# A change to a kernel

A Trainium2 kernel in raw Bass. Each change is traced through the code before it is run; then its result is given, and at the end why.

## The inputs

The reference program's inputs, by name, type and shape:

~~~text
x: float32 [32, 32, 256]
cond_2048: float32 [32, 256]
L0_cond_W_ih: float32 [256, 768]
L0_cond_W_hh: float32 [256, 768]
L0_cond_b_ih: float32 [768]
L0_cond_b_hh: float32 [768]
L0_attn_Wq: float32 [2048, 256]
L0_attn_Wk: float32 [2048, 256]
L0_attn_Wv: float32 [2048, 256]
L0_attn_Wo: float32 [256, 2048]
L0_attn_bo: float32 [256]
L0_cond2_b: float32 [256]
L0_ffn_router_w: float32 [8, 256]
L0_ffn_w1: float32 [8, 256, 128]
L0_ffn_w2: float32 [8, 256, 128]
L0_ffn_w3: float32 [8, 128, 256]
~~~

## The kernel

This version passes the check below. Parts that the changes do not touch are left out, as marked.

~~~python
from contextlib import ExitStack
import concourse.bass as bass
from concourse import mybir
F32 = mybir.dt.float32
F16 = mybir.dt.float16
U32 = mybir.dt.uint32
ALU = mybir.AluOpType
ACT = mybir.ActivationFunctionType
AX = mybir.AxisListType
P = 128
BATCH, STEPS, DIM = 32, 32, 256
TOKENS = BATCH * STEPS
KC = DIM // P
HEADS, HEAD_DIM = 32, 64
HALF = HEAD_DIM // 2
PER_GROUP = P // HALF
GROUPS = HEADS // PER_GROUP
CB = 4
CW = DIM // CB
TILE_B = P // STEPS
TILES = TOKENS // P
BH = BATCH // 2
TH = TOKENS // 2
TILES_H = TILES // 2
HP = PER_GROUP // 2
VW = PER_GROUP * HEAD_DIM
EXPERTS, FF = 8, 128
CH_GROUPS = DIM // CB
QUARTERS = 4
QB = BATCH // QUARTERS
QT = TOKENS // QUARTERS
QTILES = QT // P
SPLIT = 256.0
QKV_COLS = KC * 3 * DIM
WO_COLS = HP * DIM
W1_COLS = EXPERTS * KC * FF
W3_COLS = EXPERTS * DIM
RW_COLS = KC * EXPERTS
W1_AT, W2_AT, W3_AT = 0, W1_COLS, 2 * W1_COLS
QKV_AT = W3_AT + W3_COLS
WO_AT = QKV_AT + QKV_COLS
RW_AT = WO_AT + WO_COLS
SPLIT_COLS = RW_AT + RW_COLS
A_LOOPS = STEPS // 2
SPLIT_STEP = SPLIT_COLS // A_LOOPS
assert SPLIT_STEP * A_LOOPS == SPLIT_COLS
ROT = 6
TAB_MASK = ROT * STEPS
TAB_IDENT = TAB_MASK + STEPS
TAB_IOTA = TAB_IDENT + P
TAB_COLS = TAB_IOTA + EXPERTS
def block_kernel(nc: bass.Bass, x_t, h0, w_ih, w_hh, gate_bias, w_first, w_qkv, w_o, bo, tables, w_conv, conv_b, out):
    ctx = ExitStack()
    with ctx:
        def sb(name, shape, dt=F32):
            return ctx.enter_context(nc.sbuf_tensor(name, shape, dt))
        def pb(name, shape):
            return ctx.enter_context(nc.psum_tensor(name, shape, F32))
        def sem(name):
            return ctx.enter_context(nc.semaphore(name))
        ps_s = pb("ps_s", [P, 2, 512])
        ps_qk = pb("ps_qk", [P, 4, 512])
        ps_o = pb("ps_o", [P, 2, 512])
        xT = sb("xT", [P, KC, STEPS + 2, BATCH])
        x2 = sb("x2", [P, KC, BATCH, STEPS])
# ... lines 66 to 99 left out
        conv_raw = w_gru[:, :, :, :, :].rearrange("p a k c g -> p (a k c g)")[:, 0:CH_GROUPS * STEPS]\
            .rearrange("p (g t) -> p g t", g=CH_GROUPS)
        conv_w = xT[:, :, :, :].rearrange("p k t b -> p (k t b)")[:, 0:CH_GROUPS * STEPS].bitcast(F16)\
            .rearrange("p (g t n) -> p g t n", g=CH_GROUPS, n=2)
        conv_bd = k_bd[:, :, :, :, :].rearrange("p a b h t -> p (a b h t)").bitcast(F16)\
# ... lines 105 to 116 left out
        logits = sb("logits", [P, TILES, EXPERTS])
        top = sb("top", [P, TILES, 8])
        top_at = sb("top_at", [P, TILES, 8], U32)
        top_f = sb("top_f", [P, TILES, 8])
        route = sb("route", [P, TILES, 4])
        pick = sb("pick", [P, TILES, 3, EXPERTS])
# ... lines 123 to 125 left out
        iota = tab[:, TAB_IOTA:TAB_IOTA + EXPERTS]
        def qkv_w(w, kind, k):
            a = QKV_AT + (k * 3 + kind) * DIM
            return w[:, a:a + DIM]
        def over(table, n):
            return table.rearrange("p (o t) -> p o t", o=1).broadcast_to([P, n, STEPS])
# ... lines 132 to 157 left out
        x2_updated = sem("x2_updated")
# ... lines 159 to 167 left out
        scored = sem("scored")
# ... lines 169 to 175 left out
        prob_turned = sem("prob_turned")
        attended = sem("attended")
        o_headed = sem("o_headed")
        o_split = sem("o_split")
        o_projected = sem("o_projected")
        conv_loaded = sem("conv_loaded")
        conv_w_headed = sem("conv_w_headed")
        conv_w_split = sem("conv_w_split")
        conv_bd_act = sem("conv_bd_act")
        conv_bd_pool = sem("conv_bd_pool")
        x_turned = sem("x_turned")
        x_headed = sem("x_headed")
        x_split = sem("x_split")
        convolved = sem("convolved")
        y_turned = sem("y_turned")
        y_headed = sem("y_headed")
        y_split = sem("y_split")
        routed = sem("routed")
        residual_turned = sem("residual_turned")
        residual_ready = sem("residual_ready")
        top_found = sem("top_found")
        top_cast = sem("top_cast")
        margin_ready = sem("margin_ready")
        odds_ready = sem("odds_ready")
        shares_ready = sem("shares_ready")
        picks_ready = sem("picks_ready")
        gates_summed = sem("gates_summed")
        expanded = sem("expanded")
        silu_ready = sem("silu_ready")
        hidden_ready = sem("hidden_ready")
        hidden_headed = sem("hidden_headed")
        hidden_split = sem("hidden_split")
        contracted = sem("contracted")
        combined = sem("combined")
        stored = sem("stored")
        block = ctx.enter_context(nc.Block())
        @block.sync
        def _(sp):
# ... lines 214 to 223 left out
            sp.wait_ge(gates_ready, STEPS)
            sp.dma_start(conv_raw, w_conv).then_inc(conv_loaded, 16)
            with sp.Fori(1, GROUPS - 1) as j:
                sp.wait_ge(v_w_ready, j)
# ... lines 228 to 237 left out
        def _(pe):
            def three(ps, a_hi, a_lo, b_hi, b_lo, first, last):
                pe.matmul(ps, a_lo, b_hi, start=first, stop=False)
                pe.matmul(ps, a_hi, b_lo, start=False, stop=False)
                return pe.matmul(ps, a_hi, b_hi, start=False, stop=last)
# ... lines 243 to 291 left out
            def score(g, half):
                pe.wait_ge(k_spread, g * 2 + (half + 1))
                pe.wait_ge(qk_rotated, g * 4 + (2 * half + 2))
                for tile in range(TILES_H):
                    for part in range(2):
                        for b in range(TILE_B):
                            seq = half * BH + tile * TILE_B + b
                            mm = pe.matmul(ps_s[STEPS * b:STEPS * (b + 1), half, tile * P:(tile + 1) * P],
                                           q_s[:, part, seq, :], k_bd[:, part, seq, :, :],
                                           start=(part == 0), stop=(part == 1), skip_group_check=True)
                mm.then_inc(scored, 1)
            def attend(g, par, half, banks_free):
                pe.wait_ge(prob_turned, g * 2 + (half + 1))
# ... lines 305 to 317 left out
            def project_o(g):
                for m in range(KC):
                    for half in range(2):
                        for hp in range(HP):
                            at = WO_AT + hp * DIM + m * P
                            mm = three(ps_qk[:, 2 * m + half, :], w_hi[:, at:at + P], w_lo[:, at:at + P],
                                       o_hi[:, hp, half * TH:(half + 1) * TH], o_lo[:, hp, half * TH:(half + 1) * TH],
                                       hp == 0, hp == HP - 1)
                        mm.then_inc(o_projected, 1)
            def group(g, par, first=False, last=False):
                score(g, 0)
                score(g, 1)
                if not first:
                    pe.wait_ge(o_split, g * 4)
                    pe.wait_ge(o_w_ready, g)
                    pe.wait_ge(qk_products, g * 4 + 4)
                    project_o(g - 1)
                if not last:
                    pe.wait_ge(qk_w_ready, g + 1)
                    pe.wait_ge(x2_updated, g * 4 + 4)
                    project_qk(g + 1, 0)
                    pe.wait_ge(v_w_ready, g + 1)
                    project_v(g + 1)
                    project_qk(g + 1, 1)
                attend(g, par, 0, g * 4 + (4 if last else 8))
                attend(g, par, 1, None)
# ... lines 344 to 352 left out
            group(GROUPS - 1, (GROUPS - 1) % 2, last=True)
            pe.wait_ge(o_split, 4 * GROUPS)
            pe.wait_ge(x2_updated, 4 * GROUPS)
            pe.wait_ge(o_w_ready, GROUPS)
            project_o(GROUPS - 1)
            def turn_residual(tiles):
                for tile in tiles:
                    bank = (ps_s, ps_o)[tile // TILES_H]
                    at = tile % TILES_H * DIM
                    for m in range(KC):
                        a, b = divmod(at + m * P, 512)
                        mm = pe.matmul(bank[:, a, b:b + P], x2[:, m, tile * TILE_B:(tile + 1) * TILE_B, :], ident,
                                       start=True, stop=True)
                mm.then_inc(residual_turned, 1)
            def convolve(m):
                pe.wait_ge(x_split, m + 1)
                for d in range(STEPS):
                    w = conv_bd[:, m * STEPS + d].rearrange("p c t n -> p (c t) n")
                    cols = slice(d * BATCH, (d + 1) * BATCH)
                    a, b = divmod(d * BATCH, 512)
                    mm = three(ps_qk[:, 2 * m + a, b:b + BATCH], w[:, :, 0], w[:, :, 1],
                               xc_hi[:, m, cols], xc_lo[:, m, cols], True, True)
                mm.then_inc(convolved, 1)
            def expand(n, e):
                for i, at in enumerate((W1_AT, W2_AT)):
                    for k in range(KC):
                        a = at + (e * KC + k) * FF
                        mm = three(ps_s[:, e % 2, i * QT:(i + 1) * QT], w_hi[:, a:a + FF], w_lo[:, a:a + FF],
                                   y_hi[:, k, bass.ds(n * QT, QT)], y_lo[:, k, bass.ds(n * QT, QT)], k == 0, k == KC - 1)
                mm.then_inc(expanded, 1)
            def contract(e):
                a = W3_AT + e * DIM
                for q in range(QTILES):
                    mm = three(ps_o[:, e % 2, q * DIM:(q + 1) * DIM],
                               hid_hi[:, e % 2, q * P:(q + 1) * P], hid_lo[:, e % 2, q * P:(q + 1) * P],
                               w_hi[:, a:a + DIM], w_lo[:, a:a + DIM], True, True)
                mm.then_inc(contracted, 1)
            pe.wait_ge(consts_loaded, 48)
            pe.wait_ge(x2_updated, 4 * GROUPS + 4)
            turn_residual(range(TILES_H))
            pe.wait_ge(conv_bd_act, 1)
            pe.wait_ge(conv_bd_pool, 2)
            convolve(0)
            turn_residual(range(TILES_H, TILES))
            convolve(1)
            pe.wait_ge(y_split, KC)
            for tile in range(TILES):
                for k in range(KC):
                    a = RW_AT + k * EXPERTS
                    mm = three(ps_qk[:, 0, tile * EXPERTS:(tile + 1) * EXPERTS],
                               y_hi[:, k, tile * P:(tile + 1) * P], y_lo[:, k, tile * P:(tile + 1) * P],
                               w_hi[:, a:a + EXPERTS], w_lo[:, a:a + EXPERTS], k == 0, k == KC - 1)
            mm.then_inc(routed, 1)
            pe.wait_ge(residual_ready, 2)
            def experts(n, first=False):
                for e in range(EXPERTS):
                    if not (first and e < 2):
                        pe.wait_ge(hidden_ready, n * EXPERTS + (e - 1))
                    expand(n, e)
                    if not (first and e < 2):
                        pe.wait_ge(hidden_split, n * EXPERTS + (e - 1))
                        if not (first and e < 4):
                            pe.wait_ge(combined, n * EXPERTS + (e - 3))
                        contract((e - 2) % EXPERTS)
# ... lines 417 to 425 left out
        def _(act):
            act.wait_ge(bias_zeroed, 1)
            for row in (0, 32):
                act.dma_start(bias_raw[row:row + 2, :, :], gate_bias).then_inc(bias_loaded, 16)
            nc.scalar.preload_act_table(ACT.Exp)
            act.wait_ge(gru_loaded, 64)
            act.wait_ge(consts_loaded, 48)
            with act.Fori(0, A_LOOPS) as i:
                for u in range(2):
                    t = i * 2 + u
                    act.wait_ge(gates_ready, t + 1)
                    nc.scalar.activation(rz[:, :], ps_o[:, u, CW:3 * CW], ACT.Tanh, scale=0.5).then_inc(rz_ready, 1)
                    act.wait_ge(cand_summed, t + 1)
                    nc.scalar.activation(cand[:, 2, :], cand[:, 1, :], ACT.Tanh).then_inc(cand_ready, 1)
            for m in range(KC):
                nc.scalar.activation(x2[:, m, :, :], xT[:, m, 0:STEPS, :].rearrange("p t b -> p b t"), ACT.Identity,
                                     bias=bo_s[:, m:m + 1]).then_inc(x2_updated, 2)
            def spread_k(j, half):
                act.wait_ge(qk_rotated, j * 4 + (2 * half + 2))
                for h in range(PER_GROUP):
                    rows = slice(HALF * h, HALF * (h + 1))
                    last = nc.scalar.copy(k_bd[rows, :, half * BH:(half + 1) * BH, h, :],
                                          k_s[rows, :, half * BH:(half + 1) * BH, :])
                last.then_inc(k_spread, 1)
            def exponent(g, half):
                act.wait_ge(shifted, g * 2 + (half + 1))
                nc.scalar.activation(prob[:, half, :, :], soft[:, half, :, :], ACT.Exp).then_inc(exp_ready, 1)
            def head_o(g, n):
                act.wait_ge(attended, g * 4 + (n + 1))
                half, hp = n // 2, n % 2
                nc.scalar.copy(o_hi[:, hp, half * TH:(half + 1) * TH], ps_o[:, hp, :]).then_inc(o_headed, 1)
            def take_v(j, par):
                for n in range(TILES // 2):
                    act.wait_ge(v_projected, j * 4 + (n + 1))
                    nc.scalar.copy(v_s[:, par, 2 * n:2 * n + 2, :], ps_o[:, n % 2, :]).then_inc(v_ready, 1)
            act.wait_ge(k_diag_zeroed, 2)
            take_v(0, 0)
            spread_k(0, 0)
            spread_k(0, 1)
            def group(g, par, last=False):
                exponent(g, 0)
                exponent(g, 1)
                if not last:
                    take_v(g + 1, 1 - par)
                    spread_k(g + 1, 0)
                for n in range(3):
                    head_o(g, n)
                if not last:
                    spread_k(g + 1, 1)
                head_o(g, 3)
            group(0, 0)
            with act.Fori(0, (GROUPS - 2) // 2) as i:
                for par in range(2):
                    group(i * 2 + (par + 1), 1 - par)
            exponent(GROUPS - 1, 0)
            exponent(GROUPS - 1, 1)
            act.wait_ge(conv_w_split, 1)
            for c in range(2):
                rows = slice(STEPS * c, STEPS * (c + 1))
                last = nc.scalar.copy(conv_bd[rows, :, c], conv_w[rows, :, :, :])
            last.then_inc(conv_bd_act, 1)
            for n in range(4):
                head_o(GROUPS - 1, n)
            nc.scalar.preload_act_table(ACT.Silu)
            for m in range(KC):
                act.wait_ge(x_turned, m + 1)
                nc.scalar.copy(xc_hi[:, m, :].rearrange("p (c b) -> p b c", b=BATCH), x_turned_f[:, m]).then_inc(x_headed, 1)
            for half in range(2):
                act.wait_ge(residual_turned, half + 1)
                bank = (ps_s, ps_o)[half]
                nc.scalar.copy(out_f[:, half * TILES_H:(half + 1) * TILES_H, :].rearrange("p n c -> p (n c)"),
                               bank[:, :, :].rearrange("p a c -> p (a c)")).then_inc(residual_ready, 1)
            for m in range(KC):
                act.wait_ge(y_turned, m + 1)
                nc.scalar.activation(y_hi[:, m, :], y_turned_f[:, m].rearrange("p b t -> p (b t)"), ACT.Identity,
                                     bias=conv_bs[:, m:m + 1]).then_inc(y_headed, 1)
            act.wait_ge(margin_ready, 1)
            nc.scalar.activation(route[:, :, 1:2], route[:, :, 0:1], ACT.Tanh, scale=0.5 / SPLIT).then_inc(odds_ready, 1)
            def silu(n, e, first):
                act.wait_ge(expanded, n * EXPERTS + (e + 1))
                if not (first and e < 2):
                    act.wait_ge(hidden_ready, n * EXPERTS + (e - 1))
                nc.scalar.activation(gate_f[:, e % 2, :], ps_s[:, e % 2, 0:QT], ACT.Silu, scale=1.0 / SPLIT)\
                    .then_inc(silu_ready, 1)
            def head_hidden(n, e, first):
                act.wait_ge(hidden_ready, n * EXPERTS + (e + 1))
                if not (first and e < 2):
                    act.wait_ge(contracted, n * EXPERTS + (e - 1))
                nc.scalar.copy(hid_hi[:, e % 2, :], hid_f[:, e % 2, :]).then_inc(hidden_headed, 1)
            def quarter(n, first=False):
                for e in range(EXPERTS):
                    silu(n, e, first)
                    head_hidden(n, e, first)
            quarter(0, first=True)
            with act.Fori(1, QUARTERS) as n:
                quarter(n)
        @block.vector
        def _(dve):
            nc.vector.memset(bias_raw[:, :, :], 0.0).then_inc(bias_zeroed, 1)
            nc.vector.memset(ones16[:, :], 1.0).then_inc(bias_ready, 1)
            nc.vector.memset(k_bd[:, 0, :, :, :], 0.0).then_inc(k_diag_zeroed, 1)
# ... lines 527 to 529 left out
            dve.wait_ge(bias_ready, 2)
            nc.vector.tensor_tensor(bias16[32:64, :, :], bias_raw[32:64, :, :], bias16[32:64, :, :], ALU.subtract)\
                .then_inc(bias_ready, 1)
            dve.wait_ge(gru_loaded, 64)
            nc.vector.transpose(stateT[:, 1, :, :].rearrange("p e b -> p (e b)"), state[:, :]).then_inc(state_ready, 1)
            with dve.Fori(0, A_LOOPS) as i:
                for u in range(2):
# ... lines 537 to 543 left out
                    nc.vector.scalar_tensor_tensor(cand[:, 1, :], cand[:, 0, :], 0.5, ps_o[:, u, 0:CW], ALU.mult, ALU.add)\
                        .then_inc(cand_summed, 1)
                    nc.vector.tensor_scalar(blend[:, 1, :], z, 0.5, 0.5, ALU.mult, ALU.add).then_inc(z_ready, 1)
                    dve.wait_ge(z_ready, t + 1)
                    nc.vector.tensor_tensor(blend[:, 2, :], blend[:, 1, :], state[:, :], ALU.mult).then_inc(blend_ready, 1)
                    dve.wait_ge(cand_ready, t + 1)
                    nc.vector.tensor_tensor(blend[:, 3, :], cand[:, 2, :], blend[:, 0, :], ALU.mult).then_inc(blend_ready, 1)
                    dve.wait_ge(blend_ready, t * 2 + 2)
                    nc.vector.tensor_tensor(state[:, :], blend[:, 3, :], blend[:, 2, :], ALU.add).then_inc(state_new, 1)
                    dve.wait_ge(hs_saved, t + 1)
                    dve.wait_ge(state_new, t + 1)
                    nc.vector.transpose(stateT[:, u, :, :].rearrange("p e b -> p (e b)"), state[:, :]).then_inc(state_ready, 1)
            def rotate(j, half, pair):
                n = 2 * half + pair
                dve.wait_ge(qk_projected, j * 4 + (n + 1))
                if isinstance(j, int) and j == 0:
                    if n >= 2:
                        dve.wait_ge(qk_rotated, n - 1)
                else:
                    dve.wait_ge(qk_rotated, j * 4 + (n - 1))
                cos, sin, neg = rot[3 * pair:3 * pair + 3]
                src = ps_qk[:, 2 * pair:2 * pair + 2, :].rearrange("p a (b t) -> p a b t", b=BH)
                into = prods[:, pair, :, :].rearrange("p n (a b t) -> p n a b t", a=2, b=BH)
                nc.vector.tensor_tensor(into[:, 0].rearrange("p a b t -> p (a b) t"), src.rearrange("p a b t -> p (a b) t"),
                                        over(cos, 2 * BH), ALU.mult)
                nc.vector.tensor_tensor(into[:, 1, 0], src[:, 1], over(neg, BH), ALU.mult)
                nc.vector.tensor_tensor(into[:, 1, 1], src[:, 0], over(sin, BH), ALU.mult).then_inc(qk_products, 1)
            rows = TILES_H * PER_GROUP
            def wide(a, half):
                return stats[:, half, a, :].rearrange("p (r o) -> p r o", o=1).broadcast_to([P, rows, STEPS])
            def softmax_front(g, half):
                dve.wait_ge(scored, g * 2 + (half + 1))
                nc.vector.tensor_tensor(soft[:, half, :, :], ps_s[:, half, :].rearrange("p (r t) -> p r t", t=STEPS),
                                        over(mask, rows), ALU.add).then_inc(masked, 1)
                dve.wait_ge(masked, g * 2 + (half + 1))
                nc.vector.tensor_reduce(stats[:, half, 0, :], soft[:, half, :, :], AX.X, ALU.max).then_inc(max_ready, 1)
                dve.wait_ge(max_ready, g * 2 + (half + 1))
                nc.vector.tensor_tensor(soft[:, half, :, :], soft[:, half, :, :], wide(0, half), ALU.subtract)\
                    .then_inc(shifted, 1)
            dve.wait_ge(pool_set, 1)
            def softmax_back(g, half):
                dve.wait_ge(exp_ready, g * 2 + (half + 1))
                nc.vector.tensor_reduce(stats[:, half, 1, :], prob[:, half, :, :], AX.X, ALU.add).then_inc(sum_ready, 1)
                dve.wait_ge(sum_ready, g * 2 + (half + 1))
                nc.vector.reciprocal(stats[:, half, 2, :], stats[:, half, 1, :]).then_inc(rsum_ready, 1)
                dve.wait_ge(rsum_ready, g * 2 + (half + 1))
                nc.vector.tensor_tensor(soft[:, half, :, :], prob[:, half, :, :], wide(2, half), ALU.mult)\
                    .then_inc(prob_ready, 1)
                dve.wait_ge(prob_ready, g * 2 + (half + 1))
                for b in range(TILE_B):
                    part = slice(STEPS * b, STEPS * (b + 1))
                    last = nc.vector.transpose(p_bd[part, half, :, STEPS * b:STEPS * (b + 1)], soft[part, half, :, :])
                last.then_inc(prob_turned, 1)
            def tail_o(g, n):
                half, hp = n // 2, n % 2
                dve.wait_ge(o_headed, g * 4 + (n + 1))
                cols = slice(half * TH, (half + 1) * TH)
                nc.vector.tensor_tensor(o_lo[:, hp, cols], ps_o[:, hp, :], o_hi[:, hp, cols], ALU.subtract)\
                    .then_inc(o_split, 1)
            def add_o(g):
                dve.wait_ge(x2_updated, g * 4 + 4)
                for m in range(KC):
                    for half in range(2):
                        dve.wait_ge(o_projected, g * 4 + (2 * m + half + 1))
                        part = x2[:, m, half * BH:(half + 1) * BH, :].rearrange("p b t -> p (b t)")
                        nc.vector.scalar_tensor_tensor(part, ps_qk[:, 2 * m + half, :], 1.0 / (SPLIT * SPLIT), part,
                                                       ALU.mult, ALU.add).then_inc(x2_updated, 1)
            dve.wait_ge(consts_loaded, 48)
            for half in range(2):
                for pair in range(2):
                    rotate(0, half, pair)
            def group(g, first=False, last=False):
                softmax_front(g, 0)
                softmax_front(g, 1)
                if not first:
                    add_o(g - 1)
                softmax_back(g, 0)
                if not last:
                    rotate(g + 1, 0, 0)
                    rotate(g + 1, 0, 1)
                softmax_back(g, 1)
                if not last:
                    rotate(g + 1, 1, 0)
                    rotate(g + 1, 1, 1)
                for n in range(4):
                    tail_o(g, n)
            group(0, first=True)
            with dve.Fori(1, GROUPS - 1) as g:
                group(g)
            group(GROUPS - 1, last=True)
            def turn_x(m):
                dve.wait_ge(x2_updated, 4 * GROUPS + 2 * (m + 1))
                nc.vector.transpose(x_turned_f[:, m].rearrange("p b c -> p (b c)"), x2[:, m, :, :].rearrange("p b t -> p (b t)"))\
                    .then_inc(x_turned, 1)
            def tail_x(m):
                dve.wait_ge(x_headed, m + 1)
                nc.vector.tensor_tensor(xc_lo[:, m, :].rearrange("p (c b) -> p b c", b=BATCH), x_turned_f[:, m],
                                        xc_hi[:, m, :].rearrange("p (c b) -> p b c", b=BATCH), ALU.subtract)\
                    .then_inc(x_split, 1)
            def turn_y(m):
                dve.wait_ge(convolved, m + 1)
                nc.vector.transpose(y_turned_f[:, m], ps_qk[:, 2 * m:2 * m + 2, :].rearrange("p a (c b) -> p b (a c)", b=BATCH))\
                    .then_inc(y_turned, 1)
            def tail_y(m):
                dve.wait_ge(y_headed, m + 1)
                nc.vector.scalar_tensor_tensor(y_lo[:, m, :], y_turned_f[:, m].rearrange("p b t -> p (b t)"),
                                               conv_bs[:, m:m + 1], y_hi[:, m, :], ALU.add, ALU.subtract).then_inc(y_split, 1)
            add_o(GROUPS - 1)
            turn_x(0)
            turn_x(1)
            tail_x(0)
            tail_x(1)
            turn_y(0)
            turn_y(1)
            tail_y(0)
            tail_y(1)
            dve.wait_ge(routed, 1)
            nc.vector.tensor_copy(logits[:, :, :], ps_qk[:, 0, 0:TILES * EXPERTS].rearrange("p (q e) -> p q e", q=TILES))
            dve.drain()
            for q in range(TILES):
                nc.vector.max(top[:, q, :], logits[:, q, :])
            dve.drain()
            nc.vector.tensor_tensor(route[:, :, 0:1], top[:, :, 0:1], top[:, :, 1:2], ALU.subtract)\
                .then_inc(margin_ready, 1)
            for q in range(TILES):
                nc.vector.max_index(top_at[:, q, :], top[:, q, :], logits[:, q, :]).then_inc(top_found, 1)
            dve.wait_ge(top_found, TILES)
            nc.vector.tensor_copy(top_f[:, :, :], top_at[:, :, :]).then_inc(top_cast, 1)
            dve.wait_ge(odds_ready, 1)
            nc.vector.tensor_scalar(route[:, :, 2:3], route[:, :, 1:2], 0.5 / SPLIT, 0.5 / SPLIT, ALU.mult, ALU.add)
            nc.vector.tensor_scalar(route[:, :, 3:4], route[:, :, 1:2], -0.5 / SPLIT, 0.5 / SPLIT, ALU.mult, ALU.add)\
                .then_inc(shares_ready, 1)
            dve.wait_ge(top_cast, 1)
            dve.wait_ge(shares_ready, 1)
            for q in range(TILES):
                for s in range(2):
                    last = nc.vector.tensor_scalar(pick[:, q, s, :], iota, top_f[:, q, s:s + 1], route[:, q, 2 + s:3 + s],
                                                   ALU.is_equal, ALU.mult)
            last.then_inc(picks_ready, 1)
            dve.wait_ge(picks_ready, 1)
            nc.vector.tensor_tensor(pick[:, :, 2, :], pick[:, :, 0, :], pick[:, :, 1, :], ALU.add).then_inc(gates_summed, 1)
            def hidden(n, e, first):
                dve.wait_ge(silu_ready, n * EXPERTS + (e + 1))
                if not (first and e < 2):
                    dve.wait_ge(hidden_split, n * EXPERTS + (e - 1))
                nc.vector.scalar_tensor_tensor(hid_f[:, e % 2, :], ps_s[:, e % 2, QT:2 * QT], 1.0 / SPLIT,
                                               gate_f[:, e % 2, :], ALU.mult, ALU.mult).then_inc(hidden_ready, 1)
            def tail_hidden(n, e):
                dve.wait_ge(hidden_headed, n * EXPERTS + (e + 1))
                nc.vector.tensor_tensor(hid_lo[:, e % 2, :], hid_f[:, e % 2, :], hid_hi[:, e % 2, :], ALU.subtract)\
                    .then_inc(hidden_split, 1)
            def combine(n, e, contracted_by, first):
                dve.wait_ge(contracted, contracted_by)
                if not (first and e == 0):
                    dve.wait_ge(combined, contracted_by - 1)
                for q in range(QTILES):
                    tile = bass.ds(n * QTILES + q, 1)
                    row = out_f[:, tile, :].rearrange("p o c -> p (o c)")
                    last = nc.vector.scalar_tensor_tensor(row, ps_o[:, e % 2, q * DIM:(q + 1) * DIM],
                                                          pick[:, tile, 2, e:e + 1].rearrange("p o c -> p (o c)"), row,
                                                          ALU.mult, ALU.add)
                last.then_inc(combined, 1)
            def quarter(n, first=False):
                for e in range(EXPERTS):
                    hidden(n, e, first)
                    if e >= 2:
                        combine(n, e - 2, n * EXPERTS + (e - 1), first)
                    elif not first:
                        combine(n - 1, EXPERTS + e - 2, n * EXPERTS + (e - 1), False)
                    tail_hidden(n, e)
            dve.wait_ge(gates_summed, 1)
            dve.wait_ge(residual_ready, 2)
            quarter(0, first=True)
            with dve.Fori(1, QUARTERS) as n:
                quarter(n)
            for e in range(EXPERTS - 2, EXPERTS):
                combine(QUARTERS - 1, e, (QUARTERS - 1) * EXPERTS + (e + 1), False)
        @block.gpsimd
        def _(pool):
            nc.gpsimd.memset(split_by[:, :], SPLIT).then_inc(hs_saved, 2)
            nc.gpsimd.memset(xT[:, :, STEPS:STEPS + 2, :], 0.0).then_inc(o_w_ready, 1)
            nc.gpsimd.memset(p_bd[:, :, :, :], 0.0).then_inc(pool_set, 1)
            pool.wait_ge(pool_set, 1)
            pool.wait_ge(gru_loaded, 64)
            for u in range(2):
                nc.gpsimd.tensor_copy(x_now[:, u, :, :], xT[:, :, u, :]).then_inc(x_ready, 1)
            pool.wait_ge(first_loaded, 16)
            with pool.Fori(0, A_LOOPS) as i:
                cols = bass.ds(i * SPLIT_STEP, SPLIT_STEP)
                for u in range(2):
                    t = i * 2 + u
                    now = bass.ds(t, 1)
                    pool.wait_ge(x_projected, t + 1)
                    nc.gpsimd.tensor_copy(x_now[:, u, :, :], xT[:, :, bass.ds(t + 2, 1), :].rearrange("p k o b -> p k (o b)"))\
                        .then_inc(x_ready, 1)
                    pool.wait_ge(state_ready, t + 2)
                    hi = hs_hi[:, :, :, now].rearrange("p k b o -> p k (b o)")
                    lo = hs_lo[:, :, :, now].rearrange("p k b o -> p k (b o)")
                    nc.gpsimd.tensor_copy(hi, stateT[:, u, :, :]).then_inc(hs_hi_saved, 1)
                    if u == 0:
                        nc.gpsimd.tensor_tensor(arena[:, cols], arena[:, cols],
                                                split_by[:, 0:1].broadcast_to([P, SPLIT_STEP]), ALU.mult).then_inc(w_scaled, 1)
                    pool.wait_ge(hs_hi_saved, t + 1)
                    nc.gpsimd.tensor_tensor(lo, stateT[:, u, :, :], hi, ALU.subtract).then_inc(hs_saved, 1)
                    if u == 0:
                        pool.wait_ge(w_scaled, i + 1)
                        nc.gpsimd.tensor_copy(w_hi[:, cols], arena[:, cols]).then_inc(w_headed, 1)
                    else:
                        pool.wait_ge(w_headed, i + 1)
                        nc.gpsimd.tensor_tensor(w_lo[:, cols], arena[:, cols], w_hi[:, cols], ALU.subtract)\
                            .then_inc(w_split, 1)
            def add_products(j, half, pair):
                n = 2 * half + pair
                pool.wait_ge(qk_products, j * 4 + (n + 1))
                into = (q_s, k_s)[pair][:, :, half * BH:(half + 1) * BH, :].rearrange("p a b t -> p a (b t)")
                both = prods[:, pair, :, :].rearrange("p n (a c) -> p n a c", a=2)
                nc.gpsimd.tensor_tensor(into, both[:, 0], both[:, 1], ALU.add).then_inc(qk_rotated, 1)
            qkv_view = raw_qkv[:, :].rearrange("p (k c) -> p k c", k=KC)
            def split_part(w, lo, hi):
                return w[:, QKV_AT:QKV_AT + QKV_COLS].rearrange("p (k c) -> p k c", k=KC)[:, :, lo:hi]
            def split_cols(raw, head, tail, order, ready):
                by = split_by[:, 0:1]
                by = by.broadcast_to([P, raw.shape[1]]) if len(raw.shape) == 2 else \
                    by.rearrange("p (o c) -> p o c", o=1).broadcast_to([P, raw.shape[1], raw.shape[2]])
                nc.gpsimd.tensor_tensor(head, raw, by, ALU.mult).then_inc(w_headed, 1)
                pool.wait_ge(w_headed, order)
                nc.gpsimd.tensor_tensor(raw, raw, by, ALU.mult).then_inc(w_scaled, 1)
                pool.wait_ge(w_scaled, order)
                nc.gpsimd.tensor_tensor(tail, raw, head, ALU.subtract).then_inc(ready, 1)
            def split_v(j, order):
                pool.wait_ge(qkv_loaded, j * 16)
                pool.wait_ge(v_projected, j * 4)
                split_cols(qkv_view[:, :, 2 * DIM:], split_part(w_hi, 2 * DIM, 3 * DIM), split_part(w_lo, 2 * DIM, 3 * DIM),
                           order, v_w_ready)
            def split_qk(j, order):
                pool.wait_ge(qk_projected, j * 4)
                split_cols(qkv_view[:, :, 0:2 * DIM], split_part(w_hi, 0, 2 * DIM), split_part(w_lo, 0, 2 * DIM), order,
                           qk_w_ready)
            def split_o(j, order):
                pool.wait_ge(o_loaded, j * 16)
                pool.wait_ge(o_projected, j * 4)
                split_cols(raw_o[:, :], w_hi[:, WO_AT:WO_AT + WO_COLS], w_lo[:, WO_AT:WO_AT + WO_COLS], order, o_w_ready)
            def products(j, half):
                for pair in range(2):
                    add_products(j, half, pair)
            def group(g, order, first=False, last=False):
                if not first:
                    split_o(g, order)
                products(g + 1, 0)
                if last:
                    pool.wait_ge(conv_loaded, 16)
                    pool.wait_ge(x2_updated, 4)
                    nc.gpsimd.tensor_copy(conv_w[:, :, :, 0], conv_raw).then_inc(conv_w_headed, 1)
                    pool.wait_ge(conv_w_headed, 1)
                    nc.gpsimd.tensor_tensor(conv_w[:, :, :, 1], conv_raw, conv_w[:, :, :, 0], ALU.subtract)\
                        .then_inc(conv_w_split, 1)
                if not last:
                    split_v(g + 2, order + (0 if first else 1))
                products(g + 1, 1)
                if not last:
                    split_qk(g + 2, order + (1 if first else 2))
            products(0, 0)
            split_v(1, A_LOOPS + 1)
            products(0, 1)
            split_qk(1, A_LOOPS + 2)
            group(0, A_LOOPS + 3, first=True)
            with pool.Fori(1, GROUPS - 2) as g:
                group(g, g * 3 + (A_LOOPS + 2))
            order = 3 * (GROUPS - 2) + A_LOOPS + 2
            group(GROUPS - 2, order, last=True)
            pool.wait_ge(scored, 2 * GROUPS)
            pool.wait_ge(conv_w_split, 1)
            for c in range(2, CB):
                rows = slice(STEPS * c, STEPS * (c + 1))
                nc.gpsimd.tensor_copy(conv_bd[rows, :, c], conv_w[rows, :, :, :]).then_inc(conv_bd_pool, 1)
                pool.wait_ge(conv_bd_pool, c - 1)
            split_o(GROUPS - 1, order + 1)
def _tables(np):
    inv = (1.0 / 10000.0 ** (np.arange(0, HEAD_DIM, 2, dtype=np.float32) / np.float32(HEAD_DIM))).astype(np.float32)
    angle = (np.arange(STEPS, dtype=np.float32)[None, :] * inv[:, None]).astype(np.float32)
    cos, sin = np.cos(angle).astype(np.float32), np.sin(angle).astype(np.float32)
    t = np.zeros((P, TAB_COLS), np.float32)
    for pair, scale in enumerate((HEAD_DIM ** -0.5 / SPLIT, 1.0 / SPLIT)):
        for n, table in enumerate((cos, sin, -sin)):
            at = (3 * pair + n) * STEPS
            t[:, at:at + STEPS] = np.tile(table * np.float32(scale), (P // HALF, 1))
    q, k = np.arange(P)[:, None] % STEPS, np.arange(STEPS)[None, :]
    t[:, TAB_MASK:TAB_MASK + STEPS] = np.where(q >= k, 0.0, -1e30)
    t[:, TAB_IDENT:TAB_IDENT + P] = np.eye(P)
    t[:, TAB_IOTA:] = np.arange(EXPERTS)
    return t
def kernel(**inputs):
# ... lines 836 to 844 left out
    def state_rows(w):
        return w.reshape(CB, KC, 32, -1).transpose(0, 2, 1, 3).reshape(P, KC, -1)
# ... lines 847 to 854 left out
    def rotary_rows(w):
        return w.reshape(GROUPS, PER_GROUP, 2, HALF, DIM).transpose(0, 2, 1, 3, 4).reshape(GROUPS, DIM, DIM)
# ... lines 857 to 861 left out
    def up(w):
        return w.reshape(EXPERTS, KC, P, FF).transpose(2, 0, 1, 3).reshape(P, W1_COLS)
# ... lines 864 to 878 left out
    args = [nc.dram_tensor(f"{n}_dram", v.shape, mybir.dt.from_np(v.dtype), kind="ExternalInput").ap()
            for n, v in arrays.items()]
    out = nc.dram_tensor("out_dram", (QUARTERS, QTILES, P, DIM), F32, kind="ExternalOutput").ap()
# ... lines 882 to 885 left out
~~~

## The check

Each version is built for the chip and then run in the instruction-level simulator with its race detector on. The run must end, and the outputs must be finite and agree with the reference within bounds. A version can fail by a data race, a semaphore race, a deadlock, NaN or inf, wrong values, a read of memory that it has not written, or a refusal by the build. The simulator fills memory that was never written with NaN and refuses most reads of bytes that still belong to an earlier tile.

## Change 1, to the kernel above

~~~diff
--- before.py
+++ after.py
@@ -182,7 +182,7 @@
         conv_w_headed = sem("conv_w_headed")
         conv_w_split = sem("conv_w_split")
         conv_bd_act = sem("conv_bd_act")
-        conv_bd_pool = sem("conv_bd_pool")
+        conv_bd_dve = sem("conv_bd_dve")
         x_turned = sem("x_turned")
         x_headed = sem("x_headed")
         x_split = sem("x_split")
@@ -198,6 +198,7 @@
         margin_ready = sem("margin_ready")
         odds_ready = sem("odds_ready")
         shares_ready = sem("shares_ready")
+        places_found = sem("places_found")
         picks_ready = sem("picks_ready")
         gates_summed = sem("gates_summed")
         expanded = sem("expanded")
@@ -388,11 +389,11 @@
                                w_hi[:, a:a + DIM], w_lo[:, a:a + DIM], True, True)
                 mm.then_inc(contracted, 1)
             pe.wait_ge(consts_loaded, 48)
+            pe.wait_ge(conv_bd_act, 3)
+            pe.wait_ge(conv_bd_dve, 1)
+            convolve(0)
             pe.wait_ge(x2_updated, 4 * GROUPS + 4)
             turn_residual(range(TILES_H))
-            pe.wait_ge(conv_bd_act, 1)
-            pe.wait_ge(conv_bd_pool, 2)
-            convolve(0)
             turn_residual(range(TILES_H, TILES))
             convolve(1)
             pe.wait_ge(y_split, KC)
@@ -479,13 +480,15 @@
                     group(i * 2 + (par + 1), 1 - par)
             exponent(GROUPS - 1, 0)
             exponent(GROUPS - 1, 1)
+            def spread_conv(c):
+                rows = slice(STEPS * c, STEPS * (c + 1))
+                nc.scalar.copy(conv_bd[rows, :, c], conv_w[rows, :, :, :]).then_inc(conv_bd_act, 1)
             act.wait_ge(conv_w_split, 1)
-            for c in range(2):
-                rows = slice(STEPS * c, STEPS * (c + 1))
-                last = nc.scalar.copy(conv_bd[rows, :, c], conv_w[rows, :, :, :])
-            last.then_inc(conv_bd_act, 1)
+            spread_conv(0)
+            spread_conv(1)
             for n in range(4):
                 head_o(GROUPS - 1, n)
+            spread_conv(2)
             nc.scalar.preload_act_table(ACT.Silu)
             for m in range(KC):
                 act.wait_ge(x_turned, m + 1)
@@ -600,14 +603,14 @@
                 cols = slice(half * TH, (half + 1) * TH)
                 nc.vector.tensor_tensor(o_lo[:, hp, cols], ps_o[:, hp, :], o_hi[:, hp, cols], ALU.subtract)\
                     .then_inc(o_split, 1)
-            def add_o(g):
-                dve.wait_ge(x2_updated, g * 4 + 4)
-                for m in range(KC):
-                    for half in range(2):
-                        dve.wait_ge(o_projected, g * 4 + (2 * m + half + 1))
-                        part = x2[:, m, half * BH:(half + 1) * BH, :].rearrange("p b t -> p (b t)")
-                        nc.vector.scalar_tensor_tensor(part, ps_qk[:, 2 * m + half, :], 1.0 / (SPLIT * SPLIT), part,
-                                                       ALU.mult, ALU.add).then_inc(x2_updated, 1)
+            def add_o(g, m):
+                if m == 0:
+                    dve.wait_ge(x2_updated, g * 4 + 4)
+                for half in range(2):
+                    dve.wait_ge(o_projected, g * 4 + (2 * m + half + 1))
+                    part = x2[:, m, half * BH:(half + 1) * BH, :].rearrange("p b t -> p (b t)")
+                    nc.vector.scalar_tensor_tensor(part, ps_qk[:, 2 * m + half, :], 1.0 / (SPLIT * SPLIT), part,
+                                                   ALU.mult, ALU.add).then_inc(x2_updated, 1)
             dve.wait_ge(consts_loaded, 48)
             for half in range(2):
                 for pair in range(2):
@@ -616,8 +619,13 @@
                 softmax_front(g, 0)
                 softmax_front(g, 1)
                 if not first:
-                    add_o(g - 1)
+                    for m in range(KC):
+                        add_o(g - 1, m)
                 softmax_back(g, 0)
+                if last:
+                    dve.wait_ge(conv_w_split, 1)
+                    rows = slice(STEPS * (CB - 1), P)
+                    nc.vector.tensor_copy(conv_bd[rows, :, CB - 1], conv_w[rows, :, :, :]).then_inc(conv_bd_dve, 1)
                 if not last:
                     rotate(g + 1, 0, 0)
                     rotate(g + 1, 0, 1)
@@ -648,40 +656,44 @@
                 dve.wait_ge(y_headed, m + 1)
                 nc.vector.scalar_tensor_tensor(y_lo[:, m, :], y_turned_f[:, m].rearrange("p b t -> p (b t)"),
                                                conv_bs[:, m:m + 1], y_hi[:, m, :], ALU.add, ALU.subtract).then_inc(y_split, 1)
-            add_o(GROUPS - 1)
-            turn_x(0)
-            turn_x(1)
-            tail_x(0)
-            tail_x(1)
+            for m in range(KC):
+                add_o(GROUPS - 1, m)
+                turn_x(m)
+                tail_x(m)
             turn_y(0)
             turn_y(1)
             tail_y(0)
             tail_y(1)
-            dve.wait_ge(routed, 1)
-            nc.vector.tensor_copy(logits[:, :, :], ps_qk[:, 0, 0:TILES * EXPERTS].rearrange("p (q e) -> p q e", q=TILES))
-            dve.drain()
-            for q in range(TILES):
-                nc.vector.max(top[:, q, :], logits[:, q, :])
-            dve.drain()
-            nc.vector.tensor_tensor(route[:, :, 0:1], top[:, :, 0:1], top[:, :, 1:2], ALU.subtract)\
-                .then_inc(margin_ready, 1)
-            for q in range(TILES):
-                nc.vector.max_index(top_at[:, q, :], top[:, q, :], logits[:, q, :]).then_inc(top_found, 1)
-            dve.wait_ge(top_found, TILES)
-            nc.vector.tensor_copy(top_f[:, :, :], top_at[:, :, :]).then_inc(top_cast, 1)
-            dve.wait_ge(odds_ready, 1)
-            nc.vector.tensor_scalar(route[:, :, 2:3], route[:, :, 1:2], 0.5 / SPLIT, 0.5 / SPLIT, ALU.mult, ALU.add)
-            nc.vector.tensor_scalar(route[:, :, 3:4], route[:, :, 1:2], -0.5 / SPLIT, 0.5 / SPLIT, ALU.mult, ALU.add)\
-                .then_inc(shares_ready, 1)
-            dve.wait_ge(top_cast, 1)
-            dve.wait_ge(shares_ready, 1)
-            for q in range(TILES):
-                for s in range(2):
-                    last = nc.vector.tensor_scalar(pick[:, q, s, :], iota, top_f[:, q, s:s + 1], route[:, q, 2 + s:3 + s],
-                                                   ALU.is_equal, ALU.mult)
-            last.then_inc(picks_ready, 1)
-            dve.wait_ge(picks_ready, 1)
-            nc.vector.tensor_tensor(pick[:, :, 2, :], pick[:, :, 0, :], pick[:, :, 1, :], ALU.add).then_inc(gates_summed, 1)
+            def choose():
+                dve.wait_ge(routed, 1)
+                nc.vector.tensor_copy(logits[:, :, :], ps_qk[:, 0, 0:TILES * EXPERTS].rearrange("p (q e) -> p q e", q=TILES))
+                dve.drain()
+                for q in range(TILES):
+                    nc.vector.max(top[:, q, :], logits[:, q, :])
+                dve.drain()
+                nc.vector.tensor_tensor(route[:, :, 0:1], top[:, :, 0:1], top[:, :, 1:2], ALU.subtract)\
+                    .then_inc(margin_ready, 1)
+                for q in range(TILES):
+                    nc.vector.max_index(top_at[:, q, :], top[:, q, :], logits[:, q, :]).then_inc(top_found, 1)
+                dve.wait_ge(top_found, TILES)
+                nc.vector.tensor_copy(top_f[:, :, :], top_at[:, :, :]).then_inc(top_cast, 1)
+                dve.wait_ge(odds_ready, 1)
+                nc.vector.tensor_scalar(route[:, :, 2:3], route[:, :, 1:2], 0.5 / SPLIT, 0.5 / SPLIT, ALU.mult, ALU.add)
+                nc.vector.tensor_scalar(route[:, :, 3:4], route[:, :, 1:2], -0.5 / SPLIT, 0.5 / SPLIT, ALU.mult, ALU.add)\
+                    .then_inc(shares_ready, 1)
+                dve.wait_ge(top_cast, 1)
+                def every_expert(a):
+                    return a.rearrange("p q (s o) -> p q s o", o=1).broadcast_to([P, TILES, 2, EXPERTS])
+                nc.vector.tensor_tensor(pick[:, :, 0:2, :], every_expert(top_f[:, :, 0:2]),
+                                        iota.rearrange("p (q s e) -> p q s e", q=1, s=1).broadcast_to([P, TILES, 2, EXPERTS]),
+                                        ALU.is_equal).then_inc(places_found, 1)
+                dve.wait_ge(places_found, 1)
+                dve.wait_ge(shares_ready, 1)
+                nc.vector.tensor_tensor(pick[:, :, 0:2, :], pick[:, :, 0:2, :], every_expert(route[:, :, 2:4]), ALU.mult)\
+                    .then_inc(picks_ready, 1)
+                dve.wait_ge(picks_ready, 1)
+                nc.vector.tensor_tensor(pick[:, :, 2, :], pick[:, :, 0, :], pick[:, :, 1, :], ALU.add).then_inc(gates_summed, 1)
+                dve.wait_ge(gates_summed, 1)
             def hidden(n, e, first):
                 dve.wait_ge(silu_ready, n * EXPERTS + (e + 1))
                 if not (first and e < 2):
@@ -705,13 +717,14 @@
                 last.then_inc(combined, 1)
             def quarter(n, first=False):
                 for e in range(EXPERTS):
+                    if first and e == 2:
+                        choose()
                     hidden(n, e, first)
                     if e >= 2:
                         combine(n, e - 2, n * EXPERTS + (e - 1), first)
                     elif not first:
                         combine(n - 1, EXPERTS + e - 2, n * EXPERTS + (e - 1), False)
                     tail_hidden(n, e)
-            dve.wait_ge(gates_summed, 1)
             dve.wait_ge(residual_ready, 2)
             quarter(0, first=True)
             with dve.Fori(1, QUARTERS) as n:
@@ -790,13 +803,6 @@
                 if not first:
                     split_o(g, order)
                 products(g + 1, 0)
-                if last:
-                    pool.wait_ge(conv_loaded, 16)
-                    pool.wait_ge(x2_updated, 4)
-                    nc.gpsimd.tensor_copy(conv_w[:, :, :, 0], conv_raw).then_inc(conv_w_headed, 1)
-                    pool.wait_ge(conv_w_headed, 1)
-                    nc.gpsimd.tensor_tensor(conv_w[:, :, :, 1], conv_raw, conv_w[:, :, :, 0], ALU.subtract)\
-                        .then_inc(conv_w_split, 1)
                 if not last:
                     split_v(g + 2, order + (0 if first else 1))
                 products(g + 1, 1)
@@ -811,12 +817,12 @@
                 group(g, g * 3 + (A_LOOPS + 2))
             order = 3 * (GROUPS - 2) + A_LOOPS + 2
             group(GROUPS - 2, order, last=True)
-            pool.wait_ge(scored, 2 * GROUPS)
-            pool.wait_ge(conv_w_split, 1)
-            for c in range(2, CB):
-                rows = slice(STEPS * c, STEPS * (c + 1))
-                nc.gpsimd.tensor_copy(conv_bd[rows, :, c], conv_w[rows, :, :, :]).then_inc(conv_bd_pool, 1)
-                pool.wait_ge(conv_bd_pool, c - 1)
+            pool.wait_ge(conv_loaded, 16)
+            pool.wait_ge(x2_updated, 4)
+            nc.gpsimd.tensor_copy(conv_w[:, :, :, 0], conv_raw).then_inc(conv_w_headed, 1)
+            pool.wait_ge(conv_w_headed, 1)
+            nc.gpsimd.tensor_tensor(conv_w[:, :, :, 1], conv_raw, conv_w[:, :, :, 0], ALU.subtract)\
+                .then_inc(conv_w_split, 1)
             split_o(GROUPS - 1, order + 1)
 def _tables(np):
     inv = (1.0 / 10000.0 ** (np.arange(0, HEAD_DIM, 2, dtype=np.float32) / np.float32(HEAD_DIM))).astype(np.float32)
~~~

### Trace

1. The diff, in its order.
 - Semaphore `conv_bd_pool` gives way to `conv_bd_dve`; `places_found` is added.
 - PE: `convolve(0)` moves ahead of the `x2_updated` wait and of `turn_residual(range(TILES_H))`. It waits `conv_bd_act` 3 and `conv_bd_dve` 1. Banks: `ps_qk` 0 and 1, `ps_s` 0 and 1.
 - ACT: `spread_conv` for c = 0, 1, then c = 2 after the last `head_o`, one increment each.
 - DVE: `add_o(g, m)` handles one m. The last group copies c = 3 of `conv_bd`. The tail becomes add, turn, tail per m.
 - DVE: the routing becomes `choose()`, with `pick` computed by two broadcast `tensor_tensor` operations, called in `quarter` when `first and e == 2`. The outer wait on `gates_summed` goes, and one stands at the end of `choose`.
 - Pool: the `conv_w` split moves out of the group, after `products(g + 1, 1)`. The pool copies into `conv_bd` and their `scored` wait go.

2. Who writes the four blocks of `conv_bd`? c = 0, 1, 2 come from ACT, and c = 3 from DVE with `rows = slice(96, 128)`. `conv_bd_act` climbs 1, 2, 3, and all increments come from one engine; PE waits 3. `conv_bd_dve` reaches 1. The old name `conv_bd_pool` appears in no remaining printed line. All four blocks are awaited before `convolve(0)`.

3. `conv_bd` overlays `k_bd`, which `score` reads. Can DVE overwrite it while PE still scores? The DVE copy follows `softmax_front(GROUPS - 1, 1)`, whose `dve.wait_ge(scored, g * 2 + (half + 1))` at g = 7, half = 1 is `scored` 16, the last score. Its increment is on the last matmul, and the Trainium skill says matmuls complete in program order. On ACT, `exponent(7, 1)` waits `shifted` 16, which DVE raises after the same wait. The removed pool wait on `scored` protected only the pool copies, which are gone.

4. Can the DVE wait on `conv_w_split` hang? Pool reaches the split after `split_o(6, ...)`, `products(7, 0)` and `products(7, 1)`. Those need `o_projected` 24, from `project_o(5)` in PE's group 6, and `qk_products` 32, from the rotations in DVE's group 6. None needs DVE to be past its group 7 wait. The pool wait `x2_updated` 4 is met by ACT's two increments of 2. `conv_raw` is loaded by sync after `gates_ready`, with no tie to DVE's last group. The wait can be met.

5. `conv_w` lies over `xT`. Its writer, pool, still waits `x2_updated` 4, after ACT's reads of `xT`. ACT and DVE read it only past `conv_w_split` 1, which is raised by the second of the ordered pool operations.

6. Does `convolve(0)` overwrite `ps_qk` banks still being read? It writes column `d * 32`, d from 0 to 31, so banks 0 and 1. It waits `x_split` 1 inside `convolve`. DVE raises that in `tail_x(0)`, after `turn_x(0)`, which waits `x2_updated` 4 * 8 + 2 = 34. The count is 4 from ACT, 28 from groups 0 to 6, and 2 from `add_o(7, 0)`, which is 34. The reads of banks 0 and 1 are then complete. `add_o(7, 1)` reads banks 2 and 3 only. `convolve(1)` waits `x_split` 2 and so follows those reads.

7. `x_turned_f`, `xc_hi` and `xc_lo` are now written while `project_o(7)` may still be at m = 1, reading `w_hi`, `w_lo`, `o_hi` and `o_lo`. Whether those names share bytes lies in lines left out, so nothing is concluded from it.

8. `turn_residual(range(TILES_H))` still follows `x2_updated` 36, so `x2` is final when it is read. ACT's order is `x_headed` for m = 0, 1, then `residual_turned` 1. PE needs only `x_split` 1 before raising `residual_turned` 1, so this part advances. `turn_y(0)` needs `convolved` 1, and `turn_y(1)` needs `convolved` 2 after `x_split` 2. These complete, and `y_split` reaches 2.

9. The new `pick` arithmetic: `top_f[:, :, 0:2]` viewed as [P, 8, 2, 1] and `iota` as [P, 1, 1, 8] both broadcast to [P, 8, 2, 8], matching `pick[:, :, 0:2, :]`. All operands are fp32 in SBUF on VectorE. `places_found` orders the equality write before the multiply, `shares_ready` orders both share columns (the second operation carries the increment, and VectorE is strict FIFO), and `picks_ready` orders the sum. Values match the old fused form.

10. `choose()` now runs at e = 2 of the first quarter. Does anything before e = 2 depend on it? Trace DVE: after `tail_y(1)` it waits `residual_ready` 2, which ACT raises before the `y_turned` copies. Then e = 0 calls `hidden(0, 0, True)`, whose first line is `dve.wait_ge(silu_ready, n * EXPERTS + (e + 1))`, value 1.

11. Who raises `silu_ready` to 1? Only ACT's `silu(0, 0, True)` in `quarter(0, first=True)`. The lines ahead of it on ACT are unchanged by the diff: after `y_headed` stand `act.wait_ge(margin_ready, 1)` and the Tanh that raises `odds_ready`. ACT cannot reach `silu` until `margin_ready` is 1.

12. Who raises `margin_ready`? Only the DVE subtraction into `route[:, :, 0:1]`, now inside `choose()`. DVE reaches it after `hidden(0, 0)`, `tail_hidden(0, 0)`, `hidden(0, 1)` and `tail_hidden(0, 1)`. The first of these is already blocked on `silu_ready` 1. So ACT waits at `margin_ready` 0 for DVE, and DVE waits at `silu_ready` 0 for ACT.

13. Could another engine break the cycle? PE raises `routed` 1, passes `residual_ready` 2, issues `expand(0, 0)` and `expand(0, 1)`, then at e = 2 waits `hidden_ready` 1, a DVE increment. It touches neither semaphore of the cycle. Pool has finished. Before the change, routing ran on DVE ahead of the quarter, so `margin_ready` was raised before any wait on `silu_ready`; ACT's line was not moved along with it.

14. Weighing: the new `conv_bd` owners, the `ps_qk` reuse and the `pick` shapes close on quoted lines. Step 7's overlay cannot be decided from the printed lines. The cycle of steps 10 to 12 depends on no timing and occurs on every schedule, before any expert result exists. The forecast is a deadlock between ACT at `margin_ready` and DVE at `silu_ready`.

Verdict before the run: it deadlocks (chance of passing: 3 in 100).

### Result

The version deadlocked.

~~~text
DeadlockException: Deadlock detected!
simulate(): machine quiescent with 50 timeline(s) still parked — deadlock:
  core 0 I-1472: parked on SemWait { wait: SyncWait { sync_type: semaphore, id: 174, ant_name: Some("hidden_ready"), wait_mode: sem_ge_imm, wait_value: Some(1), wait_reg: None }, receive_overhead_ns: 29 }
  core 0 I-1490: parked on Dev
~~~

## Trying a fix

Steps 10 to 13 found this fault. The parked wait on `hidden_ready` 1 is PE's at e = 2; I-1490 is cut at "Dev". ACT's `margin_ready` wait and Tanh must follow `choose()`'s move, landing after `head_hidden(0, 1)` and before `head_hidden(0, 2)`.

~~~diff
--- before.py
+++ after.py
@@ -503,6 +503,4 @@
                 nc.scalar.activation(y_hi[:, m, :], y_turned_f[:, m].rearrange("p b t -> p (b t)"), ACT.Identity,
                                      bias=conv_bs[:, m:m + 1]).then_inc(y_headed, 1)
-            act.wait_ge(margin_ready, 1)
-            nc.scalar.activation(route[:, :, 1:2], route[:, :, 0:1], ACT.Tanh, scale=0.5 / SPLIT).then_inc(odds_ready, 1)
             def silu(n, e, first):
                 act.wait_ge(expanded, n * EXPERTS + (e + 1))
@@ -518,4 +516,8 @@
             def quarter(n, first=False):
                 for e in range(EXPERTS):
+                    if first and e == 2:
+                        act.wait_ge(margin_ready, 1)
+                        nc.scalar.activation(route[:, :, 1:2], route[:, :, 0:1], ACT.Tanh, scale=0.5 / SPLIT)\
+                            .then_inc(odds_ready, 1)
                     silu(n, e, first)
                     head_hidden(n, e, first)
~~~

ACT now serves experts 0 and 1 before waiting `margin_ready` 1, so DVE reaches `choose()`, gets `odds_ready` 1 and goes on to `hidden(0, 2)`. PE's wait on `hidden_ready` 1 is met earlier. Each semaphore keeps its count, and the experts leave `ps_qk` alone, so the logits survive. The remaining risk is step 7's overlay: early writes of `x_turned_f` or `xc_hi` may race with `project_o(7)`. A pass is likelier. Chance of passing: 80 in 100.

The patched version passed the check.

The run confirms that the patched version ends with outputs within bounds; it was not run on a chip. The patch cures the deadlock and keeps `choose()` at `e == 2`. It adds no wait and gives up no part of the change: the same wait and Tanh stand later on ACT. The two hunks ran only together. The forecast's race over `x_turned_f` or `xc_hi` was a guess at left-out lines, and none was reported.

## Why change 1 failed

The rule, from the code, is that an engine passes its waits in program order, so a wait is met only if its producer needs nothing queued behind it. In the earlier kernel DVE finished the routing before `quarter(0, first=True)`, which protected ACT's line. A chip running the failing program would hang too: the Trainium skill names an unsatisfiable set of semaphore waits as a cause of hangs.

The trace in hindsight. The trace's forecast was right, and steps 10 to 13 decided it.

Step 8 is false in "PE needs only `x_split` 1 before raising `residual_turned` 1". PE also passes `conv_bd_act` 3, `conv_bd_dve` 1 and `x2_updated` 36 (4 * 8 + 4). All three can be met, so its conclusion that this part advances stands.

Step 11's "unchanged by the diff" fits the lines from `y_headed` on, but not all that ACT runs earlier: its copies into `conv_bd` were rewritten. That does not touch the cycle.

Step 7 rested on left-out lines and concluded nothing. The patched version still allows `tail_x(0)` to overlap `project_o(7)`, and the check reported no fault there.

To carry over. When a block that raises a semaphore moves later on one engine, find every wait on that semaphore, and check that no instruction queued behind such a wait feeds, directly or through other engines, a wait now standing ahead of the moved block.
